# A change to a kernel

A Trainium2 kernel in raw Bass. Each change is traced through the code before it is run; then its result is given, and at the end why.

## The inputs

The reference program's inputs, by name, type and shape:

~~~text
x: float32 [3125, 32]
src: int32 [100000]
dst: int32 [100000]
edge_attr_4: float32 [100000, 4]
L0_gnn_W1: float32 [64, 64]
L0_gnn_b1: float32 [64]
L0_gnn_W2: float32 [64, 128]
L0_gnn_b2: float32 [128]
L0_gnn_W3: float32 [128, 64]
L0_gnn_b3: float32 [64]
L0_gnn_W4: float32 [64, 32]
L0_gnn_b4: float32 [32]
L2_gnn_weight: float32 [32, 32]
L2_gnn_bias: float32 [32]
L3_gnn_Wl1: float32 [32, 256]
L3_gnn_Wr1: float32 [32, 256]
L3_gnn_att1: float32 [8, 32]
L3_gnn_b1: float32 [32]
L3_gnn_g1: float32 [32]
L3_gnn_be1: float32 [32]
L3_gnn_Wl2: float32 [32, 256]
L3_gnn_Wr2: float32 [32, 256]
L3_gnn_att2: float32 [8, 32]
L3_gnn_b2: float32 [32]
L3_gnn_g2: float32 [32]
L3_gnn_be2: float32 [32]
L3_gnn_Wl3: float32 [32, 256]
L3_gnn_Wr3: float32 [32, 256]
L3_gnn_att3: float32 [8, 32]
L3_gnn_b3: float32 [32]
L3_gnn_g3: float32 [32]
L3_gnn_be3: float32 [32]
~~~

## The kernel

This version passes the check below. Parts that the changes do not touch are left out, as marked.

~~~python
from contextlib import ExitStack
import numpy as np
import concourse.bass as bass
from concourse import mybir
ALU = mybir.AluOpType
ACT = mybir.ActivationFunctionType
AX = mybir.AxisListType
F32 = mybir.dt.float32
BF16 = mybir.dt.bfloat16
I32 = mybir.dt.int32
F16 = mybir.dt.float16
P = 128
N = 3125
C = 32
E = 100000
W = -(-N // P)
LAST = N - (W - 1) * P
BLOCK = 256
BLOCKS = -(-E // BLOCK)
STEPS = -(-(BLOCKS + W - 1) // 8) * 8
SLOTS = 2 * STEPS
G = SLOTS // 8
HALF = G // 2
ROWS = 4
NO_NODE = 8191
HID = 64
H = 8
HC = H * C
LAYERS = 3
PIECES = 16
PIECE = 4
CHUNK = PIECES * PIECE
CHUNKS = SLOTS // CHUNK
Q = SLOTS // PIECES
LAG = 10
SPAN = 512
FOLD = SPAN // P
GROUPS = -(-W // FOLD)
# ... lines 39 to 44 left out
TAB = C + 3 * C // 2
ZC = HC + H
HK = C + 1
PC = H * HK
# ... lines 49 to 52 left out
def build(nc, x, edge_blocks, L0, W_gcn, b_gcn, gat, out):
    with ExitStack() as ctx:
        def sb(name, shape, dt=F32):
            return ctx.enter_context(nc.sbuf_tensor(name, shape, dt))
        def sem(name):
            return ctx.enter_context(nc.semaphore(name))
# ... lines 59 to 64 stand in the diff
        XQ = sb("XQ", [P, QUADS * P])
        T1 = XQ[:, 0:W * C].rearrange("p (w c) -> p w c", c=C)
        T2 = sb("T2", [P, W, C])
        nodecol = sb("nodecol", [P, 12, W])
        acc = sb("acc", [P, W, 272])
        idx = sb("idx", [P, SLOTS], I32)
        dloc = sb("dloc", [P, SLOTS])
        region0 = sb("region0", [P, SLOTS * H])
# ... lines 73 to 77 left out
        packed = sb("packed", [1, G], I32)
        rows = sb("rows", [P, 3, 8, TAB])
        x0_dram = nc.dram_tensor("x0_dram", [P, W * C], F32).ap()
        hot = sb("hot", [P, 2, 8, P])
        turned = sb("turned", [P, 2, 8 * P], BF16)
# ... lines 83 to 88 stand in the diff
        iota = sb("iota", [P, P])
        ones = sb("ones", [P, P])
        w1 = sb("w1", [P, P])
        w2 = sb("w2", [P, 2, P])
        w3 = sb("w3", [P, HID])
        w4 = sb("w4", [HID, C])
        bcol = sb("bcol", [P, 2])
# ... lines 96 to 112 left out
        ahead = sb("ahead", [1, 2, H, PIECES + 1])
        behind = sb("behind", [1, 2, H, PIECES + 1])
# ... lines 115 to 140 left out
        tabparts = tabf.bitcast(BF16).rearrange("p (w c) -> p w c", w=W)
# ... lines 142 to 146 left out
        step_win = accf[:, 3500:3500 + STEPS + 4]
        step_blk = accf[:, 3930:3930 + STEPS + 4]
        step_tmp = accf[:, 4360:4360 + STEPS + 4]
        o0, o1, o2 = region0[:, :], region1[:, :], region2[:, :]
        spreads = [t.rearrange("p (q r h) -> p q r h", q=Q, r=PIECES) for t in (o0, accf[:, 0:SLOTS * H])]
        blocks_i = o1[:, 0:4 * 1024].bitcast(I32).rearrange("p (g r) -> p g r", g=4)
        blocks_f = o2[:, 0:4 * 1024].rearrange("p (g r) -> p g r", g=4)
# ... lines 154 to 160 left out
        srchot = o1[:, 0:8 * (P + W)].bitcast(BF16).rearrange("p (r j c) -> p r j c", r=2, j=8)
        gone = o2[:, 4 * 1024:4 * 1024 + SLOTS]
        last = o2[:, 4 * 1024 + SLOTS:4 * 1024 + 2 * SLOTS]
        sltmp = xT[:, :, :].rearrange("p a b -> p (a b)")[:, 0:SLOTS]
        nodeT = o2[0:HID, 0:W * P]
# ... lines 166 to 171 stand in the diff
        rows4 = [rows[:, 0, :, :], rows[:, 1, :, :]] + [o0[:, 5120 + 640 * k:5120 + 640 * (k + 1)].rearrange(
            "p (j c) -> p j c", j=8) for k in range(2)]
        parts4 = [r.rearrange("p j c -> p (j c)").bitcast(BF16).rearrange("p (j c) -> p j c", j=8) for r in rows4]
        dhot = [o2[:, 1024 * k:1024 * (k + 1)].rearrange("p (j n) -> p j n", j=8) for k in range(2)]
        picked = [o2[:, 2048 + 1792 * k:2048 + 1792 * (k + 1)].rearrange("p (j g c) -> p j g c", j=8, g=GROUPS)
# ... lines 177 to 179 left out
        h1 = o1[:, 0:512]
        h2 = o1[:, 512:1536]
        h3 = o1[:, 1536:1536 + 8 * (HID + 1)].rearrange("p (j c) -> p j c", j=8)
# ... lines 183 to 188 left out
        hotb = o1[:, 2560:3584].bitcast(BF16).rearrange("p (b j n) -> p b j n", b=2, j=8)
        rowparts = [rows[:, b, :, :].rearrange("p j c -> p (j c)").bitcast(BF16).rearrange("p (j c) -> p j c", j=8)
# ... lines 191 to 200 left out
        YC = accf[:, 0:QUADS * P]
# ... lines 202 to 217 left out
        flags_turned = sem("flags_turned")
        flags_copied = sem("flags_copied")
        table_ready = sem("table_ready")
        table_stored = sem("table_stored")
        idx_made = sem("idx_made")
# ... lines 223 to 229 stand in the diff
        att_spread = sem("att_spread")
        halves_in = [sem(f"halves_in{b}") for b in range(2)]
# ... lines 232 to 235 left out
        d_made, lasts_made, e_made = sem("d_made"), sem("lasts_made"), sem("e_made")
        weight_made, fall_made, fdiag_made = sem("weight_made"), sem("fall_made"), sem("fdiag_made")
# ... lines 238 to 250 stand in the diff
        h3_summed, h3_made = sem("h3_summed"), sem("h3_made")
        agg_summed = sem("agg_summed")
        acc_added = sem("acc_added")
        src_abs, src_hot, grp_hot = sem("src_abs"), sem("src_hot"), sem("grp_hot")
        degree_step, degree_summed = sem("degree_step"), sem("degree_summed")
        r_made, r_stored = sem("r_made"), sem("r_stored")
# ... lines 257 to 261 left out
        rows_in4 = [sem(f"rows_in{q}") for q in range(4)]
# ... lines 263 to 274 left out
        xq_turned, xq_made, squared = sem("xq_turned"), sem("xq_made"), sem("squared")
        scaled, norm_turned, x_given, tab_copied = sem("scaled"), sem("norm_turned"), sem("x_given"), sem("tab_copied")
# ... lines 277 to 301 stand in the diff
        def piece_slots(g):
            c, n = g // 8, piece_of(g)
            return [CHUNK * c + PIECE * n + j for j in range(4)] + [CHUNK * c + CHUNK // 2 + PIECE * n + j for j in range(4)]
        def rows_there(l, g):
            n = l * G + g
            return rows_in3[n % 3], 16 * sum(8 - k % 2 for k in range(n % 3, n + 1, 3))
# ... lines 308 to 315 stand in the diff
        def pool_attention(pool, l):
            pool.wait_ge(table_stored, 16 * (l + 4))
            for g in range(G):
# ... lines 319 to 322 left out
                for j, s in enumerate(piece_slots(g)[0:8 - g % 2]):
                    pool.indirect_dma_start(
                        rows[:, n % 3, j, :], None, table,
                        bass.IndirectOffsetOnAxis(ap=idx[:, s:s + 1], axis=0)).then_inc(rows_in3[n % 3], 16)
        def pool_convolution(pool, pas):
            pool.wait_ge(table_stored, 16 * (pas + 1))
            for p_, g in enumerate(PLAIN):
# ... lines 330 to 332 left out
                for j in range(8):
                    pool.indirect_dma_start(
                        rows4[at % 4][:, j, :], None, table,
                        bass.IndirectOffsetOnAxis(ap=idx[:, 8 * g + j:8 * g + j + 1], axis=0)).then_inc(rows_in4[at % 4], 16)
        @block.gpsimd
        def _(pool):
# ... lines 339 to 345 left out
            pool.iota(lastmask[:, :], [[0, 1]], 0, 1, allow_small_or_imprecise_dtypes=True).then_inc(consts_made, 1)
            pool.iota(lane[:, :], [[0, 1]], 0, 1, allow_small_or_imprecise_dtypes=True).then_inc(consts_made, 1)
            pool.wait_ge(steps_made, 1)
            for g in range(4):
                pool.indirect_dma_start(
                    blocks_i[:, g, :], None, edge_blocks,
                    bass.IndirectOffsetOnAxis(ap=block_no[:, g:g + 1], axis=0)).then_inc(blocks_in, 16)
# ... lines 353 to 358 left out
        def window_of(eng, code, k):
            return nc.s_assert_within(eng.snap((code >> (5 * k)) & 31), 0, W - 1,
                                      skip_runtime_bounds_check_because="DVE clamps the windows that it packs")
        def load_windows(sp, codes, at, b):
            code = sp.value_load(codes[0:1, at], min_val=0, max_val=(1 << 20) - 1)
            for k in range(4):
                w = window_of(sp, code, k)
                sp.dma_start(xwin[:, b, k, :], table[bass.ds(w * P, P), C:TAB].bitcast(BF16)
# ... lines 367 to 386 stand in the diff
                b, c, n = g % 2, g // 8, piece_of(g)
                if l * G + g >= 2:
                    sp.wait_ge(x_made, 4 * (l * G + g - 1))
                load_windows(sp, packed2, slice(g, g + 1), b)
                for half in range(2):
                    at = 512 * (n % 2)
                    sp.dma_start(turned[:, b, 512 * half:512 * (half + 1)],
                                 turned_dram[8 * c + 4 * half + n // 2, :, at:at + 512]).then_inc(halves_in[b], 16)
            def hot_for(k):
# ... lines 396 to 398 left out
                for half in range(2):
                    at = 512 * (n % 2)
                    sp.dma_start(hot[:, b, 4 * half:4 * half + 4, :].rearrange("p j n -> p (j n)"),
                                 hot_dram[8 * c + 4 * half + n // 2, :, at:at + 512]).then_inc(hot_in[b], 16)
            def numbers_for(c):
                if c >= CHUNKS:
                    return
                at = l * CHUNKS + c
                if at >= 2:
                    sp.wait_ge(bt1_made, FOLD * (at - 1))
                first = CHUNK * c + CHUNK // 2 + 4 * PIECE + PIECE - 1
                sp.dma_start(rline1[at % 2].rearrange("p (n e) -> p n e", n=4),
                             r_dram.rearrange("a (f e) -> (a f) e", f=2)[first:first + 13:4, :].partition_broadcast(P)
                             ).then_inc(r1_in[at % 2], 16)
# ... lines 413 to 423 left out
        def sp_convolution(sp, pas):
            sp.wait_ge(table_stored, 16 * (pas + 1))
            for d, g in enumerate(DENSE):
# ... lines 427 to 434 left out
                sp.dma_start(dhot[b].rearrange("p j n -> p (j n)"), hot_dram[g, :, :]).then_inc(dhot_in[b], 16)
# ... lines 436 to 440 left out
        def _(sp):
# ... lines 442 to 446 left out
            sp.dma_start(dst_i[0:BLOCKS - full * P, full * BLOCK:(full + 1) * BLOCK],
                         edge_blocks[full * P:BLOCKS, BLOCK:2 * BLOCK]).then_inc(edges_in, 16)
            sp.dma_start(X[:, 0:W - 1, :], x[0:(W - 1) * P, :].rearrange("(w p) c -> p w c", p=P)).then_inc(x_in, 16)
            sp.dma_start(X[0:LAST, W - 1, :], x[(W - 1) * P:N, :]).then_inc(x_in, 16)
            sp.wait_ge(r_made, 1)
# ... lines 452 to 460 stand in the diff
            sp_convolution(sp, 2)
            for l in range(LAYERS):
                store_table(sp, 3 + l)
                if l == 0:
                    sp.dma_start(x0_dram, X[:, :, :].rearrange("p w c -> p (w c)")).then_inc(x0_stored, 16)
                sp_attention(sp, l)
            sp.wait_ge(x0_stored, 16)
            sp.wait_ge(bt1_made, FOLD * CHUNKS * LAYERS)
            sp.dma_start(T2[:, :, :].rearrange("p w c -> p (w c)"), x0_dram).then_inc(x0_in, 16)
            sp.wait_ge(table_ready, 4 + LAYERS)
            sp.dma_start(out[0:(W - 1) * P, :].rearrange("(w p) c -> p w c", p=P), X[:, 0:W - 1, :]).then_inc(out_stored, 16)
            sp.dma_start(out[(W - 1) * P:N, :], X[0:LAST, W - 1, :]).then_inc(out_stored, 16)
# ... lines 473 to 484 left out
        for l, (Wl, Wr, att, bias, gamma, beta) in enumerate(gat):
# ... lines 486 to 491 left out
            weights += [(attrow[l][:, :], flat.partition_broadcast(P))]
            weights += [(chan[l][q * C:(q + 1) * C, k:k + 1], v.rearrange("(p a) -> p a", a=1))
                        for q in range(4) for k, v in enumerate((bias, gamma, beta))]
            weights += [(brow[l][:, k, :], v.partition_broadcast(P)) for k, v in enumerate((bias, gamma, beta))]
# ... lines 496 to 536 stand in the diff
                n = 8 - g % 2
                act.activation(xs[:, (g // 8) % 2, g % 8, 0:n, 0:C], rows[:, (l * G + g) % 3, 0:n, 0:C], ACT.Copy).then_inc(xs_kept, 1)
            def turn(g):
                act.wait_ge(x_made, 4 * (l * G + g + 1))
                act.activation(xT[:, g % 2, :], ps[:, XT, :], ACT.Copy).then_inc(xt_ready, 1)
            def leaky(g, t):
# ... lines 543 to 545 left out
                for side in range(2):
                    act.activation(rz[g % 2][:, 2 * t + side, :], ps[:, Z + side, :], ACT.Relu).then_inc(rz_made, 1)
            def weights_of(k):
# ... lines 549 to 551 left out
                to = px[k % 2].rearrange("p (a j) c -> p a j c", a=2)
                act.activation(to[:, :, :, PC:PC + H],
                               endmax.rearrange("p (j a r) -> p a j r", j=4, a=2)[:, :, :, H * n:H * n + H],
                               ACT.Copy).then_inc(pm_made, 1)
# ... lines 556 to 606 left out
        def _(act):
# ... lines 608 to 629 left out
            for to, of in ((XQ[:, 0:512], ps[:, 2, :]), (XQ[:, 512:768], ps[:, 3, 0:256]), (XQ[0:C, 768:896], ps[0:C, 3, 256:384])):
                act.activation(to, of, ACT.Copy).then_inc(xq_made, 1)
            for l in range(LAYERS):
# ... lines 633 to 637 left out
                for n in range(YT):
                    c = min(4, 2 * W - 4 * n) * P
                    act.wait_ge(y_turned, l * YT + n + 1)
                    act.activation(yT[:, 512 * n:512 * n + c], ps[:, 1 + n % 6, 0:c], ACT.Copy).then_inc(y_copied, 1)
# ... lines 642 to 646 left out
                if l < LAYERS - 1:
                    act.wait_ge(scaled, 2 * l + 2)
# ... lines 649 to 714 stand in the diff
                d = dbase + i // 4
                b = d % 2
                pe.wait_ge(bt_made, FOLD * (d + 1))
                if 4 * dbase + i > 1:
                    pe.wait_ge(picked_made, 4 * dbase + i - 1)
                for j in range(2):
                    at = (2 * (i % 4) + j) * P
                    for k in range(FOLD):
                        n = len(range(k, W, FOLD)) * C
                        for s in range(3):
                            mm = pe.matmul(ps[:, GB + i % 2, 224 * j:224 * j + n], bt[b][:, k, at:at + P],
                                           tabparts[:, k::FOLD, (2 + s) * C:(3 + s) * C],
                                           start=(k == 0 and s == 0), stop=(k == FOLD - 1 and s == 2),
                                           skip_group_check=True)
# ... lines 729 to 776 left out
            if pas == 1:
                pe.matmul(ps[:, DEG, 0:W], zeros[:, 0:P], zeros[:, 0:W], start=False, stop=True,
                          skip_group_check=True).then_inc(degree_summed, 1)
        def pe_attention(pe, l):
            def rows_in(g):
                b = g % 2
                pe.wait_ge(xt_ready, l * G + g)
                pe.wait_ge(halves_in[b], 32 * (l * HALF + g // 2 + 1))
                pe.wait_ge(xwin_in[b], 64 * ((l + 1) * HALF + g // 2 + 1))
                pe.wait_ge(*rows_there(l, g))
                if g % 2 == 1:
                    pe.wait_ge(one_kept, (l * G + g) // 2 + 1)
                for j in range(4):
                    for s in range(3):
                        for side in range(2):
                            q, at = 64 * side, 4 * side + j
                            if at < 7 or g % 2 == 0:
                                m1 = pe.matmul(ps[q:q + C, XT, j * P:(j + 1) * P],
                                               rowparts[(l * G + g) % 3][:, at, 2 * C + s * C:2 * C + (s + 1) * C], identb[:, :],
                                               start=(s == 0), stop=(s == 2))
                            elif s == 0:
                                m3 = pe.matmul(ps[q:q + C, XT, j * P:(j + 1) * P], xs[:, (g // 8) % 2, g % 8, 7, 0:C],
                                               ident[:, :], start=True, stop=True)
                                m3.then_inc(x_made, 1)
                            m2 = pe.matmul(ps[q + C:q + 2 * C, XT, j * P:(j + 1) * P],
                                           xwin[:, b, 2 * side + j // 2, s * C:(s + 1) * C],
                                           turned[:, b, at * P:(at + 1) * P], start=(s == 0), stop=(s == 2))
                            if j == 3 and s == 2:
                                if side == 0 or g % 2 == 0:
                                    m1.then_inc(x_made, 1)
                                m2.then_inc(x_made, 1)
# ... lines 808 to 823 left out
            def logits(pair):
                m = pair[0] % 8 // 2
                pe.wait_ge(rz_made, 4 * (l * G + pair[1]) + 4)
                for t in range(2):
                    for g in pair:
                        for side in range(2):
                            at = 64 * side + 32 * (g % 2)
                            pe.matmul(ps[at:at + 32, LG, :], attblk[l][:, t, (3 - m) * H:(7 - m) * H],
                                      rz[g % 2][:, 2 * t + side, :], start=False, stop=(m == 3 and t == 1),
                                      skip_group_check=True).then_inc(l_summed, 1)
            def read_one(g):
                c, m = g // 8, g % 8 // 2
                at = l * CHUNKS + c
                pe.wait_ge(bt1_made, FOLD * (at + 1))
                if l * G + g > 1:
                    pe.wait_ge(one_picked, (l * G + g) // 2)
                for k in range(FOLD):
                    cols = len(range(k, W, FOLD)) * C
                    for s in range(3):
                        mm = pe.matmul(ps[:, AG, 272:272 + cols], bt1[at % 2][:, k, m, :],
                                       tabC[:, k::FOLD, s * C:(s + 1) * C], start=(k == 0 and s == 0),
                                       stop=(k == FOLD - 1 and s == 2), skip_group_check=True)
                mm.then_inc(one_read, 1)
# ... lines 847 to 942 left out
        def pe_attention_out(pe, l):
# ... lines 944 to 952 left out
            for n in range(YT):
# ... lines 954 to 960 left out
                for k in range(4 * n, min(4 * n + 4, 2 * W)):
                    w, t = k // 2, k % 2
                    to = ps[:, 1 + n % 6, (k % 4) * P:(k % 4 + 1) * P]
# ... lines 964 to 978 left out
            for i in range(QUADS):
                mm = pe.transpose(ps[:, 3 + i // 4, (i % 4) * P:(i % 4 + 1) * P], YC[:, i * P:(i + 1) * P], ident[:, :])
                if i in (3, QUADS - 1):
# ... lines 982 to 993 stand in the diff
            pe.wait_ge(blocks_floated, 1)
# ... lines 995 to 1002 left out
            for n in range(2 * Q // 4):
                spread = spreads[n // (Q // 4)].rearrange("p q r h -> p q (r h)")
                if n >= 8:
                    pe.wait_ge(flags_copied, n - 7)
# ... lines 1007 to 1009 left out
            pe.wait_ge(flags_copied, 2 * Q // 4)
# ... lines 1011 to 1028 left out
        def wide(ap, cols):
            return ap.unsqueeze(2).broadcast_to([ap.shape[0], ap.shape[1], cols])
        def down(ap, k):
            return ap.unsqueeze(1).broadcast_to([ap.shape[0], k, ap.shape[1]])
        @block.vector
        def _(v):
# ... lines 1035 to 1039 left out
            def tt(o, a, b, op):
                link(v.tensor_tensor(o, a, b, op))
            def ts(o, a, s1, s2, op0, op1=ALU.bypass):
                link(v.tensor_scalar(o, a, s1, s2, op0, op1))
            def stt(o, a, s_, b, op0, op1):
                link(v.scalar_tensor_tensor(o, a, s_, b, op0, op1))
            def cp(o, a):
                link(v.tensor_copy(o, a))
# ... lines 1048 to 1069 left out
            def give_table(of, first=False):
# ... lines 1071 to 1073 left out
                else:
                    v.sem_inc(x_given, 1)
                cp(hi, of)
                tt(T2[:, :, :], of, hi, ALU.subtract)
                cp(mid, T2[:, :, :])
                tt(lo, T2[:, :, :], mid, ALU.subtract)
                v.sem_inc(table_ready, 1)
# ... lines 1081 to 1100 stand in the diff
            v.memset(X[:, W - 1, :], 0.0).then_inc(x_zeroed, 1)
            v.memset(zeros[:, :], 0.0).then_inc(zeros_made, 1)
# ... lines 1103 to 1107 left out
            v.sem_inc(counts_made, 1)
            before, blk0, blk1, steps, some = (win[:, k, :] for k in range(1, 6))
# ... lines 1110 to 1137 left out
            v.sem_inc(steps_made, 1)
            ts(step_tmp, step_win, float(W - 1), None, ALU.min)
            quad = step_tmp[0:1, 0:STEPS].rearrange("p (g k) -> p g k", k=4)
            code = win[0:1, :, :].rearrange("p a b -> p (a b)")[:, 0:G]
# ... lines 1142 to 1147 left out
            for b in range(2):
                code = codes[:, b, :, :]
# ... lines 1150 to 1154 left out
            for g in range(4):
                cp(blocks_f[:, g, :], blocks_i[:, g, :])
            v.sem_inc(blocks_floated, 1)
# ... lines 1158 to 1163 stand in the diff
                for r, to in enumerate((src, dstf, prevf, nextf)):
                    v.wait_ge(slots_turned, 2 * g + r // 2 + 1)
# ... lines 1166 to 1176 left out
            for flag, to in ((prevf, spreads[0]), (last, spreads[1])):
                of = flag.rearrange("p (c r q) -> p c q r", c=CHUNKS, r=PIECES)
                to = to.rearrange("p (c q) r h -> p c q r h", c=CHUNKS)
# ... lines 1180 to 1182 left out
            v.sem_inc(flags_spread, 1)
            cp(idx[:, :], src)
            v.sem_inc(idx_made, 1)
# ... lines 1186 to 1192 left out
            ts(slint, slint, 9, None, ALU.arith_shift_right)
            cp(grp, slint)
            ones_of = grp.rearrange("p (c a b m j) -> p c a b m j", c=CHUNKS, a=2, b=2, m=4)[:, :, 1, 1, :, PIECE - 1]
            for c in range(CHUNKS):
# ... lines 1197 to 1202 stand in the diff
                tt(at, at, w1less[q * C:(q + 1) * C, :], ALU.subtract)
            ts(lastmask[:, :], lastmask[:, :], float(LAST), None, ALU.is_lt)
            cp(identb[:, :], ident[:, :])
# ... lines 1206 to 1210 left out
            v.sem_inc(weights_made, 1)
            v.wait_ge(x_in, 32)
            give_table(X[:, :, :], True)
            v.wait_ge(table_stored, 16)
# ... lines 1215 to 1243 stand in the diff
            ts(most, count, 1.0, None, ALU.max)
            link(v.reciprocal(inv, most))
            cp(rs, most)
            ts(empty[:, :], count, 0.0, -BIG, ALU.is_equal, ALU.mult)
# ... lines 1248 to 1258 left out
            def gcn(pas):
# ... lines 1260 to 1263 left out
                def found(g):
                    code = v.value_load(packed[0:1, g:g + 1], min_val=0, max_val=(1 << 20) - 1)
# ... lines 1266 to 1296 left out
                windows = {}
# ... lines 1298 to 1404 left out
            def attention(l):
                def found(k):
                    code = v.value_load(packed2[0:1, k:k + 1], min_val=0, max_val=(1 << 20) - 1)
# ... lines 1408 to 1626 left out
    rows = [_np.concatenate([src, _np.zeros(pad, src.dtype)]), _np.concatenate([dst, none[1:]]),
            _np.concatenate([none[:1], dst, none[1:]])[:-1], _np.concatenate([dst[1:], none])]
# ... lines 1629 to 1639 left out
~~~

## The check

Each version is built for the chip and then run in the instruction-level simulator with its race detector on. The run must end, and the outputs must be finite and agree with the reference within bounds. A version can fail by a data race, a semaphore race, a deadlock, NaN or inf, wrong values, a read of memory that it has not written, or a refusal by the build. The simulator fills memory that was never written with NaN and refuses most reads of bytes that still belong to an earlier tile.

## Change 1, to the kernel above

~~~diff
--- before.py
+++ after.py
@@ -59,6 +59,7 @@
         ps = ctx.enter_context(nc.psum_tensor("ps", [P, 8, 512], F32))
         table = nc.dram_tensor("table", [W * P, TAB], F32).ap()
         turned_dram = nc.dram_tensor("turned_dram", [G, P, 8 * P], BF16).ap()
+        d_dram = nc.dram_tensor("d_dram", [STEPS, BLOCK], F16).ap()
         r_dram = nc.dram_tensor("r_dram", [STEPS, BLOCK], F16).ap()
         hot_dram = nc.dram_tensor("hot_dram", [G, P, 8 * P], F32).ap()
         X = sb("X", [P, W, C])
@@ -83,6 +84,7 @@
         xwin = sb("xwin", [P, 2, 4, 3 * C], BF16)
         gmask = sb("gmask", [P, 2, 8, GROUPS])
         lanes = sb("lanes", [P, FOLD])
+        below = sb("below", [P, 4])
         xT = sb("xT", [P, 2, 512])
         ident = sb("ident", [P, P])
         identb = sb("identb", [P, P], BF16)
@@ -166,6 +168,15 @@
         grp = src
         r_int = T1[:, :, :].rearrange("p w c -> p (w c)")[:, 0:BLOCK].bitcast(I32)
         r_half = rows[:, 2, :, :].rearrange("p j c -> p (j c)").bitcast(F16)[:, 0:4 * BLOCK].rearrange("p (g r) -> p g r", g=4)
+        d_half = rows[:, 1, :, :].rearrange("p j c -> p (j c)").bitcast(F16)[:, 0:4 * BLOCK].rearrange("p (g r) -> p g r", g=4)
+        tab0 = o0[:, 0:W * 48].bitcast(BF16).rearrange("p (w c) -> p w c", w=W)
+        cand0 = o0[:, 1200:1200 + GROUPS * C].rearrange("p (g c) -> p g c", g=GROUPS)
+        bt0 = [o0[:, 1424 + 2048 * k:1424 + 2048 * (k + 1)].bitcast(BF16).rearrange("p (k n e) -> p k n e", k=FOLD, n=8)
+               for k in range(2)]
+        rline0 = [o0[:, 5520 + 512 * k:5520 + 512 * (k + 1)].bitcast(F16) for k in range(2)]
+        one0 = o0[:, 6544:6544 + 2 * C].rearrange("p (b c) -> p b c", b=2)
+        dline = [o1[:, 2560 + 512 * k:2560 + 512 * (k + 1)].bitcast(F16) for k in range(2)]
+        spanhot0 = o2[:, 5760:5760 + G * GROUPS // 2].bitcast(BF16).rearrange("p (s g) -> p s g", s=G)
         rline = [o0[:, 512 * k:512 * (k + 1)].bitcast(F16) for k in range(2)]
         bt = [o0[:, 1024 + 2048 * k:1024 + 2048 * (k + 1)].bitcast(BF16).rearrange("p (k e) -> p k e", k=FOLD)
               for k in range(2)]
@@ -223,7 +234,11 @@
         gathered = [sem(f"gathered{b}") for b in range(2)]
         rows_in3 = [sem(f"rows_in3_{b}") for b in range(3)]
         x0_stored, x0_in = sem("x0_stored"), sem("x0_in")
-        hot_made, hotb_made = sem("hot_made"), sem("hotb_made")
+        hot_made = sem("hot_made")
+        d_in = [sem(f"d_in{b}") for b in range(2)]
+        r0_in = [sem(f"r0_in{b}") for b in range(2)]
+        bt0_made, one0_read, one0_picked, one0_kept = sem("bt0_made"), sem("one0_read"), sem("one0_picked"), sem("one0_kept")
+        x0_made, tab0_kept = sem("x0_made"), sem("tab0_kept")
         hot_stored = [sem(f"hot_stored{b}") for b in range(2)]
         hot_in = [sem(f"hot_in{q}") for q in range(2)]
         firsts_made, firsts_spread = sem("firsts_made"), sem("firsts_spread")
@@ -238,13 +253,10 @@
         weight_turned, lasts_turned, endmax_copied = sem("weight_turned"), sem("lasts_turned"), sem("endmax_copied")
         fall_spread = sem("fall_spread")
         pm_made, att_summed, att_added = sem("pm_made"), sem("att_summed"), sem("att_added")
-        hot_turned = sem("hot_turned")
         turned_made = sem("turned_made")
         turned_stored = [sem(f"turned_stored{b}") for b in range(2)]
         turned_in = [sem(f"turned_in{b}") for b in range(2)]
         xwin_in = [sem(f"xwin_in{b}") for b in range(2)]
-        xd_summed = sem("xd_summed")
-        x_turned = sem("x_turned")
         xT_copied = sem("xT_copied")
         h1_summed, h1_made = sem("h1_summed"), sem("h1_made")
         h2_summed, h2_made = sem("h2_summed"), sem("h2_made")
@@ -277,25 +289,6 @@
         h3_biased, linked = sem("h3_biased"), sem("linked")
         out_stored = sem("out_stored")
         block = ctx.enter_context(nc.Block())
-        def pipelined(eng, both, front, back):
-            front(0, 0)
-            with eng.Fori(0, HALF - 1) as i:
-                both((i, 1), (i, 0))
-                both((i + 1, 0), (i, 1))
-            both((HALF - 1, 1), (HALF - 1, 0))
-            back(HALF - 1, 1)
-        def pipelined_by_three(eng, steps):
-            end = HALF - 1
-            steps((0, 0), None, None, None)
-            steps((0, 1), (0, 0), None, None)
-            steps((1, 0), (0, 1), (0, 0), None)
-            with eng.Fori(0, HALF - 2) as i:
-                steps((i + 1, 1), (i + 1, 0), (i, 1), (i, 0))
-                steps((i + 2, 0), (i + 1, 1), (i + 1, 0), (i, 1))
-            steps((end, 1), (end, 0), (end - 1, 1), (end - 1, 0))
-            steps(None, (end, 1), (end, 0), (end - 1, 1))
-            steps(None, None, (end, 1), (end, 0))
-            steps(None, None, None, (end, 1))
         n_gat = {3 + l: l for l in range(LAYERS)}
         def piece_of(g):
             return 4 * (g % 2) + g % 8 // 2
@@ -308,8 +301,9 @@
         def pool_edges(pool):
             pool.wait_ge(table_stored, 16)
             for g in range(G):
-                pool.wait_ge(x_turned, g + 1)
-                for j in range(8):
+                if g >= 2:
+                    pool.wait_ge(x0_made, g - 1)
+                for j in range(7):
                     pool.indirect_dma_start(
                         rows[:, g % 2, j, :], None, table,
                         bass.IndirectOffsetOnAxis(ap=idx[:, 8 * g + j:8 * g + j + 1], axis=0)).then_inc(gathered[g % 2], 16)
@@ -367,20 +361,50 @@
                              ).then_inc(xwin_in[b], 16)
         def sp_pass0(sp):
             sp.wait_ge(table_stored, 16)
-            def front(i, b):
-                sp.wait_ge(xd_summed, 2 * i + b + 1)
-                load_windows(sp, packed, bass.ds(2 * i + b, 1), b)
-            def back(i, b):
-                sp.wait_ge(turned_made, 2 * i + b + 1)
-                sp.wait_ge(hot_made, 2 * i + b + 1)
-                sp.dma_start(turned_dram[bass.ds(2 * i + b, 1), :, :].rearrange("a p c -> (a p) c"),
-                             turned[:, b, :]).then_inc(turned_stored[b], 16)
-                sp.dma_start(hot_dram[bass.ds(2 * i + b, 1), :, :].rearrange("a p c -> (a p) c"),
-                             hot[:, b, :, :].rearrange("p j n -> p (j n)")).then_inc(hot_stored[b], 16)
-            pipelined(sp, lambda f, k: (front(*f), back(*k)), front, back)
+            sp.wait_ge(r_stored, 128)
+            def numbers_for(g):
+                if g >= G:
+                    return
+                b = g % 2
+                if g >= 2:
+                    sp.wait_ge(turned_made, g - 1)
+                sp.dma_start(dline[b], d_dram[4 * g:4 * g + 4, :].rearrange("a r -> (a r)").partition_broadcast(P)
+                             ).then_inc(d_in[b], 16)
+            def sources_for(c):
+                if c >= CHUNKS:
+                    return
+                if c >= 2:
+                    sp.wait_ge(bt0_made, FOLD * (c - 1))
+                first = CHUNK * c + 7
+                sp.dma_start(rline0[c % 2].rearrange("p (n e) -> p n e", n=8),
+                             r_dram.rearrange("a (f e) -> (a f) e", f=2)[first:first + 57:8, :].partition_broadcast(P)
+                             ).then_inc(r0_in[c % 2], 16)
+            def windows_for(g):
+                if g >= G:
+                    return
+                if g >= 2:
+                    sp.wait_ge(x0_made, g - 1)
+                load_windows(sp, packed, slice(g, g + 1), g % 2)
+            def stores_for(g):
+                b = g % 2
+                sp.wait_ge(turned_made, g + 1)
+                sp.dma_start(turned_dram[g, :, :], turned[:, b, :]).then_inc(turned_stored[b], 16)
+                sp.wait_ge(hot_made, g + 1)
+                sp.dma_start(hot_dram[g, :, :], hot[:, b, :, :].rearrange("p j n -> p (j n)")).then_inc(hot_stored[b], 16)
+            sources_for(0)
+            for g in range(2):
+                numbers_for(g)
+                windows_for(g)
+            sources_for(1)
+            for g in range(G):
+                numbers_for(g + 2)
+                stores_for(g)
+                windows_for(g + 2)
+                if g % 8 == 5:
+                    sources_for(g // 8 + 2)
             for b in range(2):
-                sp.wait_ge(turned_stored[b], 16 * (HALF + 1))
-                sp.wait_ge(hot_stored[b], 16 * (HALF + 1))
+                sp.wait_ge(turned_stored[b], 16 * HALF)
+                sp.wait_ge(hot_stored[b], 16 * HALF)
         def sp_attention(sp, l):
             sp.wait_ge(table_stored, 16 * (l + 4))
             def rows_for(g):
@@ -452,9 +476,9 @@
             for g in range(4):
                 ns = min(P, STEPS - P * g)
                 sp.dma_start(r_dram[P * g:P * g + ns, :], r_half[0:ns, g, :]).then_inc(r_stored, 16)
+                sp.dma_start(d_dram[P * g:P * g + ns, :], d_half[0:ns, g, :]).then_inc(r_stored, 16)
             store_table(sp, 0)
             sp_pass0(sp)
-            sp.wait_ge(r_stored, 64)
             store_table(sp, 1)
             sp_convolution(sp, 1)
             store_table(sp, 2)
@@ -496,41 +520,16 @@
             weights += [(wstk[l][q * C:(q + 1) * C, t, :], Wl[:, (4 * t + q) * C:(4 * t + q + 1) * C])
                         for q in range(4) for t in range(2)]
         def act_pass0(act):
-            def front(i, b):
-                g = 2 * i + b
-                act.wait_ge(hot_turned, g + 1)
-                act.wait_ge(turned_stored[b], 16 * (i + 1))
-                act.activation(turned[:, b, :], ps[:, 0:2, :].rearrange("p k c -> p (k c)"), ACT.Copy
-                               ).then_inc(turned_made, 1)
-            def front2(i, b):
-                act.wait_ge(x_turned, 2 * i + b + 3)
-                act.activation(xT[:, b, :], ps[:, 3, :], ACT.Copy).then_inc(xT_copied, 1)
-            def widen(i, b, again):
-                g = 2 * i + b
-                act.wait_ge(hotb_made, g + 1)
-                if again:
-                    act.wait_ge(agg_summed, g - 1)
-                act.wait_ge(hot_stored[b], 16 * (i + 1))
-                act.activation(hot[:, b, :, :], hotb[:, b, :, :], ACT.Copy).then_inc(hot_made, 1)
-            def back(i, b):
-                g = 2 * i + b
-                act.wait_ge(h1_summed, g + 1)
-                act.activation(h1, ps[:, 4, :], ACT.Relu, bias=bcol[:, 0:1]).then_inc(h1_made, 1)
-            def back2(i, b):
-                g = 2 * i + b
-                act.wait_ge(h2_summed, g + 1)
-                act.activation(h2, ps[:, 5:7, :].rearrange("p k c -> p (k c)"), ACT.Relu, bias=bcol[:, 1:2]
-                               ).then_inc(h2_made, 1)
-            def steps(ahead, f, k, behind):
-                if k:
-                    back(*k)
-                    back2(*k)
-                if f:
-                    front2(*f)
-                    widen(*f, behind is not None)
-                if ahead:
-                    front(*ahead)
-            pipelined_by_three(act, steps)
+            for s in range(G + 1):
+                if s > 0:
+                    act.wait_ge(h1_summed, s)
+                    act.activation(h1, ps[:, 4, :], ACT.Relu, bias=bcol[:, 0:1]).then_inc(h1_made, 1)
+                    act.wait_ge(h2_summed, s)
+                    act.activation(h2, ps[:, 5:7, :].rearrange("p k c -> p (k c)"), ACT.Relu, bias=bcol[:, 1:2]
+                                   ).then_inc(h2_made, 1)
+                if s < G:
+                    act.wait_ge(x0_made, s + 1)
+                    act.activation(xT[:, s % 2, :], ps[:, 0, :], ACT.Copy).then_inc(xT_copied, 1)
         def act_attention(act, l):
             def keep(g):
                 act.wait_ge(*rows_there(l, g))
@@ -649,66 +648,77 @@
                     for p_, a, b in ((P, 0, 768), (C, 768, 896)):
                         act.activation(XQ[0:p_, a:b], YC[0:p_, a:b], ACT.Identity, bias=chan[l][0:p_, 2:3]).then_inc(xq_made, 1)
             act_root(act, 5 + LAYERS)
-        def pe_dst_rows(pe, b, bank):
-            for j in range(8):
-                q = 64 * (j % 2) + C
-                for s in range(3):
-                    mm = pe.matmul(ps[q:q + C, bank, (j // 2) * P:(j // 2 + 1) * P],
-                                   xwin[:, b, j // 2, s * C:(s + 1) * C], turned[:, b, j * P:(j + 1) * P],
-                                   start=(s == 0), stop=(s == 2))
-            mm.then_inc(xd_summed, 1)
-        def pe_src_rows(pe, b, bank):
-            for j in range(8):
-                q = 64 * (j % 2)
-                for s in range(3):
-                    mm = pe.matmul(ps[q:q + C, bank, (j // 2) * P:(j // 2 + 1) * P],
-                                   rowparts[b][:, j, 2 * C + s * C:2 * C + (s + 1) * C], identb[:, :],
-                                   start=(s == 0), stop=(s == 2))
-            mm.then_inc(x_turned, 1)
         def pe_pass0(pe):
-            def front_a(i, b):
-                pe.wait_ge(hotb_made, 2 * i + b + 1)
-                for j in range(8):
-                    mm = pe.matmul(ps[:, j // 4, (j % 4) * P:(j % 4 + 1) * P], hotb[:, b, j, :], identb[:, :],
+            def read_one(g):
+                c, n = g // 8, g % 8
+                pe.wait_ge(bt0_made, FOLD * (c + 1))
+                if g > 0:
+                    pe.wait_ge(one0_picked, g)
+                for k in range(FOLD):
+                    cols = len(range(k, W, FOLD)) * C
+                    for s in range(3):
+                        mm = pe.matmul(ps[:, 1, 0:cols], bt0[c % 2][:, k, n, :], tab0[:, k::FOLD, s * C:(s + 1) * C],
+                                       start=(k == 0 and s == 0), stop=(k == FOLD - 1 and s == 2), skip_group_check=True)
+                mm.then_inc(one0_read, 1)
+            def rows_in(g):
+                b = g % 2
+                pe.wait_ge(xT_copied, g)
+                pe.wait_ge(turned_made, g + 1)
+                pe.wait_ge(xwin_in[b], 64 * (g // 2 + 1))
+                pe.wait_ge(gathered[b], 112 * (g // 2 + 1))
+                pe.wait_ge(one0_kept, g + 1)
+                for i in range(4):
+                    for s in range(3):
+                        for j in (2 * i, 2 * i + 1):
+                            q, at = 64 * (j % 2), slice(i * P, (i + 1) * P)
+                            if j < 7:
+                                pe.matmul(ps[q:q + C, 0, at], rowparts[b][:, j, 2 * C + s * C:2 * C + (s + 1) * C],
+                                          identb[:, :], start=(s == 0), stop=(s == 2))
+                            elif s == 0:
+                                pe.matmul(ps[q:q + C, 0, at], one0[:, b, :], ident[:, :], start=True, stop=True)
+                            mm = pe.matmul(ps[q + C:q + 2 * C, 0, at], xwin[:, b, i, s * C:(s + 1) * C],
+                                           turned[:, b, j * P:(j + 1) * P], start=(s == 0), stop=(s == 2))
+                mm.then_inc(x0_made, 1)
+            def first_layer(g):
+                pe.wait_ge(xT_copied, g + 1)
+                pe.matmul(ps[:, 4, :], w1[:, :], xT[:, g % 2, :], start=True, stop=True).then_inc(h1_summed, 1)
+            def second_layer(g):
+                pe.wait_ge(h1_made, g + 1)
+                for q in range(2):
+                    mm = pe.matmul(ps[:, 5 + q, :], w2[64 * q:64 * q + 64, q, :], h1[64 * q:64 * q + 64, :],
                                    start=True, stop=True)
-                mm.then_inc(hot_turned, 1)
-            def front_b(i, b):
-                pe.wait_ge(turned_made, 2 * i + b + 1)
-                pe.wait_ge(xwin_in[b], 64 * (i + 1))
-                pe_dst_rows(pe, b, 3)
-            def front_c(i, b):
-                pe.wait_ge(gathered[b], 128 * (i + 1))
-                pe_src_rows(pe, b, 3)
-            def back_a(i, b):
-                g = 2 * i + b
-                pe.wait_ge(xT_copied, g + 1)
-                pe.matmul(ps[:, 4, :], w1[:, :], xT[:, b, :], start=True, stop=True).then_inc(h1_summed, 1)
-            def back_b(i, b):
-                pe.wait_ge(h1_made, 2 * i + b + 1)
-                for q in range(2):
-                    mm = pe.matmul(ps[:, 5 + q, :], w2[:, q, :], h1, start=True, stop=True)
                 mm.then_inc(h2_summed, 1)
-            def back_c(i, b):
-                pe.wait_ge(h2_made, 2 * i + b + 1)
+            def third_layer(g):
+                pe.wait_ge(h2_made, g + 1)
                 for j in range(8):
                     at = (j % 2) * 512 + (j // 2) * P
                     mm = pe.matmul(ps[:, 7, j * HID:(j + 1) * HID], h2[:, at:at + P], w3[:, :], start=True, stop=True)
                 mm.then_inc(h3_summed, 1)
-            def back_d(i, b):
-                pe.wait_ge(h3_made, 2 * i + b + 1)
-                pe.wait_ge(hot_made, 2 * i + b + 1)
-                pe.wait_ge(acc_added, 8 * i + 4 * b + 1)
+            def sums(g):
+                pe.wait_ge(h3_made, g + 1)
+                pe.wait_ge(hot_made, g + 1)
+                pe.wait_ge(acc_added, 4 * g)
                 for j in range(8):
                     k = j // 2
-                    mm = pe.matmul(ps[:, 2, k * (HID + 1):(k + 1) * (HID + 1)], hot[:, b, j, :], h3[:, j, :],
+                    mm = pe.matmul(ps[:, 2, k * (HID + 1):(k + 1) * (HID + 1)], hot[:, g % 2, j, :], h3[:, j, :],
                                    start=(j % 2 == 0), stop=(j % 2 == 1))
                 mm.then_inc(agg_summed, 1)
-            def steps(ahead, f, k, behind):
-                for step, group in ((back_a, k), (front_b, f), (back_d, behind), (back_b, k), (front_c, f),
-                                    (front_a, ahead), (back_c, k)):
-                    if group:
-                        step(*group)
-            pipelined_by_three(pe, steps)
+            pe.wait_ge(tab0_kept, 1)
+            read_one(0)
+            read_one(1)
+            for s in range(G + 2):
+                if 0 <= s - 1 < G:
+                    first_layer(s - 1)
+                if s + 2 < G:
+                    read_one(s + 2)
+                if s >= 2:
+                    sums(s - 2)
+                if 0 <= s - 1 < G:
+                    second_layer(s - 1)
+                if s < G:
+                    rows_in(s)
+                if 0 <= s - 1 < G:
+                    third_layer(s - 1)
         def pe_convolution(pe, pas):
             base, dbase = (pas - 1) * NP, (pas - 1) * ND
             def read(i):
@@ -982,12 +992,6 @@
                     mm.then_inc(norm_turned, 1)
         @block.tensor
         def _(pe):
-            pe.sem_inc(xd_summed, 2)
-            pe.sem_inc(x_turned, 2)
-            for b in range(2):
-                pe.sem_inc(turned_stored[b], 16)
-                pe.sem_inc(hot_stored[b], 16)
-            pe.sem_inc(acc_added, 1)
             pe.wait_ge(consts_made, 7)
             pe.wait_ge(counts_made, 1)
             pe.matmul(ps[:, 0, 0:W - 1], ones[:, :], win[:, 0, 1:W], start=True, stop=True).then_inc(counts_summed, 1)
@@ -1081,20 +1085,6 @@
             def out_parts():
                 return [(slice(0, 16), ps[:, 7, :].rearrange("p (w c) -> p w c", c=C)),
                         (slice(16, W), ps[:, 0, 0:(W - 16) * C].rearrange("p (w c) -> p w c", c=C))]
-            def make_hot(i, b, to, made, line=iota[:, :]):
-                v.tensor_tensor(to[:, b, :, :], wide(dloc[:, bass.ds(16 * i + 8 * b, 8)], P),
-                                down(line, 8), ALU.is_equal).then_inc(made, 1)
-            def add_steps(pas, i, b, banks, cols, between=()):
-                g = pas * G + 2 * i + b
-                code = v.value_load(packed[0:1, bass.ds(2 * i + b, 1)], min_val=0, max_val=(1 << 20) - 1)
-                windows = [window_of(v, code, k) for k in range(4)]
-                v.wait_ge(agg_summed, g + 1)
-                for k, w in enumerate(windows):
-                    at = acc[:, bass.ds(w, 1), 0:cols].rearrange("p a c -> p (a c)")
-                    v.wait_ge(acc_added, 4 * g + k + 1)
-                    v.tensor_tensor(at, at, banks[k], ALU.add).then_inc(acc_added, 1)
-                    if k < len(between):
-                        between[k]()
             for t in [w1[:, :], w2[:, :, :]] + [w[:, :, :] for w in wcat] + [w[:, :, :] for w in attblk] + [w[:, :] for w in linblk]:
                 v.memset(t, 0.0).then_inc(weights_zeroed, 1)
             v.memset(dst_i[:, (BLOCKS // P) * BLOCK:], NO_NODE).then_inc(x_zeroed, 1)
@@ -1158,6 +1148,9 @@
             for g in range(4):
                 ts(r_int, blocks_i[:, g, 0:BLOCK], SPAN - 1, None, ALU.bitwise_and)
                 cp(r_half[:, g, :], r_int)
+            ts(below[:, :], step_win[:, STEPS:STEPS + 4], -float(P), None, ALU.mult)
+            for g in range(4):
+                ts(d_half[:, g, :], blocks_f[:, g, BLOCK:2 * BLOCK], below[:, g:g + 1], None, ALU.add)
             v.sem_inc(r_made, 1)
             for g in range(4):
                 ns = min(P, STEPS - P * g)
@@ -1197,6 +1190,7 @@
                 tt(spanhot[:, 4 * c:4 * c + 4, :], wide(ones_of[:, c, :], GROUPS), down(iota[:, 0:GROUPS], 4), ALU.is_equal)
             for k in range(FOLD):
                 ts(lanes[:, k:k + 1], lane[:, 0:1], float(P * k), None, ALU.add)
+            tt(spanhot0, wide(grp.rearrange("p (g j) -> p g j", j=8)[:, :, 7], GROUPS), down(iota[:, 0:GROUPS], G), ALU.is_equal)
             v.wait_ge(weights_in, 16 * len(weights))
             for q in (1, 3):
                 at = w1[q * C:(q + 1) * C, (q // 2) * HID:(q // 2 + 1) * HID]
@@ -1215,29 +1209,79 @@
             v.wait_ge(flags_copied, 2 * Q // 4)
             link(v.memset(acc[:, :, 0:HID + 1], 0.0))
             link(v.memset(h3[:, :, HID:HID + 1], 1.0))
-            def bias0(i, b):
-                g = 2 * i + b
+            cp(ps[:, 3, 0:P], iota[:, :])
+            v.tensor_copy(tab0, tabparts[:, :, 2 * C:5 * C]).then_inc(tab0_kept, 1)
+            def turned0(g):
+                b = g % 2
+                v.wait_ge(d_in[b], 16 * (g // 2 + 1))
+                if g >= 2:
+                    v.wait_ge(x0_made, g - 1)
+                    v.wait_ge(turned_stored[b], 16 * (g // 2))
+                v.tensor_scalar(turned[:, b, :], dline[b], lanes[:, 0:1], None, ALU.is_equal).then_inc(turned_made, 1)
+            def hot0(g):
+                b = g % 2
+                if g == 0:
+                    v.wait_ge(tab0_kept, 1)
+                if g >= 2:
+                    v.wait_ge(agg_summed, g - 1)
+                    v.wait_ge(hot_stored[b], 16 * (g // 2))
+                v.tensor_tensor(hot[:, b, :, :], wide(dloc[:, 8 * g:8 * g + 8], P), down(ps[:, 3, 0:P], 8),
+                                ALU.is_equal).then_inc(hot_made, 1)
+            def stationary0(c, k):
+                if k == 0:
+                    v.wait_ge(r0_in[c % 2], 16 * (c // 2 + 1))
+                    if c >= 2:
+                        v.wait_ge(one0_read, 8 * (c - 1))
+                v.tensor_scalar(bt0[c % 2][:, k, :, :].rearrange("p n e -> p (n e)"), rline0[c % 2], lanes[:, k:k + 1],
+                                None, ALU.is_equal).then_inc(bt0_made, 1)
+            def pick0(g):
+                v.wait_ge(one0_read, g + 1)
+                if g > 0:
+                    v.wait_ge(one0_kept, g)
+                v.tensor_tensor(cand0, ps[:, 1, 0:GROUPS * C].rearrange("p (g c) -> p g c", g=GROUPS),
+                                wide(spanhot0[:, g, :], C), ALU.mult).then_inc(one0_picked, 1)
+                v.wait_ge(one0_picked, g + 1)
+                if g >= 2:
+                    v.wait_ge(x0_made, g - 1)
+                v.tensor_reduce(one0[:, g % 2, :], cand0.rearrange("p g c -> p c g"), AX.X, ALU.add).then_inc(one0_kept, 1)
+            def bias0(g):
                 v.wait_ge(h3_summed, g + 1)
+                if g > 0:
+                    v.wait_ge(agg_summed, g)
                 v.tensor_tensor(h3[:, :, 0:HID], ps[:, 7, :].rearrange("p (j c) -> p j c", j=8),
                                 down(b3row[:, :], 8), ALU.add).then_inc(h3_biased, 1)
                 v.wait_ge(h3_biased, g + 1)
                 v.tensor_scalar(h3[:, :, 0:HID], h3[:, :, 0:HID], 0.0, None, ALU.max).then_inc(h3_made, 1)
-            def steps0(ahead, f, k, behind):
-                if ahead:
-                    if k:
-                        v.wait_ge(hot_turned, 2 * ahead[0] + ahead[1] - 1)
-                        v.wait_ge(hot_made, 2 * ahead[0] + ahead[1] - 1)
-                    make_hot(*ahead, hotb, hotb_made)
-                if behind:
-                    add0(*behind)
-                if k:
-                    bias0(*k)
-            def add0(i, b):
-                add_steps(0, i, b, [ps[:, 2, k * (HID + 1):(k + 1) * (HID + 1)] for k in range(4)], HID + 1)
-            pipelined_by_three(v, steps0)
-            v.wait_ge(acc_added, 4 * G + 1)
+            def add0(g):
+                code = v.value_load(packed[0:1, g:g + 1], min_val=0, max_val=(1 << 20) - 1)
+                windows = [window_of(v, code, k) for k in range(4)]
+                v.wait_ge(agg_summed, g + 1)
+                for k, w in enumerate(windows):
+                    at = acc[:, bass.ds(w, 1), 0:HID + 1].rearrange("p a c -> p (a c)")
+                    if g + k > 0:
+                        v.wait_ge(acc_added, 4 * g + k)
+                    v.tensor_tensor(at, at, ps[:, 2, k * (HID + 1):(k + 1) * (HID + 1)], ALU.add).then_inc(acc_added, 1)
+            turned0(0)
+            for k in range(FOLD):
+                stationary0(0, k)
+            pick0(0)
+            pick0(1)
+            for s in range(G + 2):
+                if s >= 2:
+                    bias0(s - 2)
+                if s + 1 < G:
+                    turned0(s + 1)
+                if s + 2 < G:
+                    pick0(s + 2)
+                if s >= 2:
+                    add0(s - 2)
+                if s < G:
+                    hot0(s)
+                if 2 <= s % 8 < 6 and s // 8 + 1 < CHUNKS:
+                    stationary0(s // 8 + 1, s % 8 - 2)
+            v.wait_ge(acc_added, 4 * G)
             for b in range(2):
-                v.wait_ge(hot_stored[b], 16 * (HALF + 1))
+                v.wait_ge(hot_stored[b], 16 * HALF)
             v.sem_inc(small_asked, 1)
             count, most, inv, rs, dis, out_rs = (nodecol[:, k, :] for k in (0, 1, 3, 4, 5, 7))
             cp(count, acc[:, :, HID])
~~~

### Trace

1. Hunks in diff order.
 - `d_dram` and `below` are added.
 - New views. In `o0`: `tab0` 0:1200, `cand0` 1200:1424, `bt0` 1424:5520, `rline0` 5520:6544, `one0` 6544:6608. In `o1`: `dline` 2560:3584. In `o2`: `spanhot0` 5760:6124. In `rows[:,1]`: `d_half`.
 - Semaphores: `d_in`, `r0_in`, `bt0_made`, `one0_*`, `x0_made` and `tab0_kept` are added; `hotb_made`, `hot_turned`, `xd_summed` and `x_turned` are removed. The two pipelining helpers go.
 - Pool gathers 7 slots per group, gated by `x0_made`.
 - SP pass 0 is unrolled. The `r_stored` wait moves to its start, with value 128, and eight stores replace four.
 - ACT pass 0 keeps only h1, h2 and xT.
 - PE pass 0 uses bank 0 for rows, 1 for the slot read, 2 for sums, 4 to 7 for the layers. The priming increments go.
 - Vector makes `d_half`, `spanhot0`, a copy of iota in bank 3, `turned`, `hot`, `bt0`, the picks and the additions.

2. Sizes. STEPS=416, SLOTS=832, G=104, HALF=52, CHUNKS=13, GROUPS=7. `o0` has 832*8=6656 columns, so 6608 fits. `bt0` has 2048 words = 4096 bf16 = 4*8*128. `rline0` and `dline` have 512 words = 1024 f16. For c=12, `first`=775 and rows 775, 783, ..., 831 exist of 832. `d_half` needs 1024 f16 and 640 words give 1280. The shapes close.

3. Do the numbers survive f16? The local destination is `dst - 128*window`. A match needs 0 to 127, exact in f16. A far value may round, but stays far from the lanes. `r_half` holds 0 to 511. Nothing is lost.

4. PE row-group rules. `w2[64*q:64*q+64, q, :]` and `h1[64*q:64*q+64, :]` start at the same partition, 0 or 64, and write separate banks 5 and 6. In `rows_in`, j even writes partitions 0:32 and 32:64, j odd 64:96 and 96:128, so the interleaved `start` flags lie in different quadrants. The `j == 7` fp32 identity matmul stands alone in its quadrant; earlier sums there have already stopped. Legal.

5. Counts on the gathers. Seven DMAs of 16 give 112 per group, and PE waits `112 * (g // 2 + 1)`. For g=2, Pool waits `x0_made >= 1`, after group 0's reads of the same buffer. For g=103 it waits 102. Agrees.

6. Can the new pipeline stall? At s=2 PE runs `first_layer(1)`, `read_one(4)`, `sums(0)`. `sums(0)` needs `h3_made` 1 from vector's `bias0(0)`, first in vector's step 2, needing `h3_summed` 1 from PE step 1. `read_one(4)` needs `one0_picked` 4, from `pick0(3)` at vector step 1. `hot0(2)` needs `agg_summed` 1, from `sums(0)`. `rows_in(2)` needs `turned_made` 3 and `one0_kept` 3, both made by vector step 1. At a middle trip, s=10: `stationary0(2,0)` waits `one0_read >= 8`, long met; `read_one(16)` at s=14 needs `bt0_made` 12, complete at s=13. At s=105 only `sums(103)`, `bias0(103)` and `add0(103)` remain. SP's `numbers_for(g+2)` waits `turned_made >= g+1`, which needs nothing later from SP. No cycle shows.

7. Removed primes. `acc_added` no longer starts at 1, and the end wait is `4 * G`; `turned_stored` and `hot_stored` end at `16 * HALF`. Whether later passes count `acc_added` in omitted lines, so that a base shift there matters, cannot be checked from the print.

8. Bank 3 hosts an iota copy by vector, with `hot0` reading it. Is anyone else in bank 3? ACT's flag copies are behind `v.wait_ge(flags_copied, 2 * Q // 4)`, just before, and pass 0 no longer puts PE there. `tab0` at `o0[0:1200]` is likewise written by vector after that wait, so vector's own new `o0` writes are ordered behind the flag turning.

9. The same question for SP: what orders its DMA into `rline0` = `o0[:, 5520:6544]`? `spreads[0]` is all of `o0`, written by vector before `v.sem_inc(flags_spread, 1)`. PE then reads it in `for n in range(2 * Q // 4)`; trips n=0 to 12 cover `spreads[0]`, 512 columns each, so n=10 (5120:5632), n=11 and n=12 (6144:6656) touch `rline0`. PE finishes only as ACT copies: n=12 needs `flags_copied >= 5`.

10. SP's chain to `sources_for(0)` is `wait r_made`, store r and d, `store_table(sp, 0)`, `wait table_stored 16`, `wait r_stored 128`, then the DMA at once. `store_table` presumably follows `table_ready`, from `give_table(X[:, :, :], True)`. On vector that call comes before `v.wait_ge(table_stored, 16)`, and `flags_copied` is waited for only after that. The printed vector lines between `flags_spread` and `give_table` wait for `weights_in` and `x_in`, neither of which follows PE's flag turns. Thus no printed edge runs from PE's reads of `o0` to SP's write into it. `sources_for(1)` fills the other half, 6032:6544, just as freely. The old pass 0 had no SP DMA into `o0`; `rline` comes in later passes. This is an unordered read and write of the same SBUF bytes.

11. A second place: `d_half` in `rows[:, 1]`. SP's d stores read it, signalling `r_stored`. Pool's gather for g=1 writes `rows[:, 1]` with no `x0_made` wait, after `table_stored >= 16` only. The table store is issued after the d stores, but the Trainium skill's DMA page says completion is not FIFO on one issuing engine, and that one DMA's semaphore says nothing of another's data. SP waits for `r_stored` 128, but Pool does not follow that wait. `r_half` sat in `rows[:, 2]`, which pass 0 never gathers into, so the hazard is new.

12. `dline` in `o1[2560:3584]` overlaps `blocks_i`. Vector's reads of it precede `r_made`, and SP follows that. Pool's block gathers were awaited before those reads. Closes. `spanhot0` starts at 5760, where `last` ends; its other neighbours are in omitted lines.

13. Weighing. Values, counts and progress look sound. Two accesses lack an edge: SP's `rline0` DMA against PE's reads of `spreads[0]`, and Pool's gather into `rows[:, 1]` against the d stores. An omitted wait inside `store_table` or `pool_edges`' callers could close one of them; the printed lines close neither. Both come early in pass 0, ahead of any output. The forecast is a data race.

Verdict before the run: it fails with a data race (chance of passing: 14 in 100).

### Result

The version failed with a data race.

~~~text
RaceCondition: Single-core race (core 0)
WRITE(region0) without proper synchronization with prior op READ(region0) which is PE instruction #77, but this WRITE is only synchronized with PE instructions through #33. The current op is SDMA packets on HWDGE queue of SP (qSPDynamicHW) engines 0,1,2,3,4,5,6,7,8,9,10,11,12,13,14,15 (#13 on engine 0).
Prior Instruction I-50810 :  PE Matmult out=[dt.float32@ps_set+1408:[[4096, 128], [1, 128]]] in=[dt.float32@ident_set:[[128, 128], [1, 128]], dt.float32@region0_set+5504:[[6656, 128], [1, 128]]] start_tensor_calc=True stop_tensor_calc=True is_transpose=True tile_size=(128, 128) tile_position=(0, 0)  update:S[flags_turned]++1
Current Instruction I-12971 :  SP DMACopy wait:S[r_stored]>=128 out=[dt.float16@region0_set+11040:[[13312, 128], [128, 8], [1, 128]]] in=[dt.float16@r_dram_set+896:[[0, 128], [1024, 8], [1, 128]]] queue=qSPDynamicHW mode=Copy oob_is_err=True cce_op=AluOpType.bypass single_packet=False ant_dge_precooked=True  update:S[r0_in0]+=16
~~~

## Trying a fix

Steps 9 and 10 found this fault. PE instruction #77 reads `region0` at 5504, inside `rline0`, while the SP write at f16 offset 11040, column 5520, waits only for `r_stored`. SP needs all 26 `flags_copied`; step 11's gather needs `r_stored` 128 on Pool.

~~~diff
--- before.py
+++ after.py
@@ -300,4 +300,5 @@
             return rows_in3[n % 3], 16 * sum(8 - k % 2 for k in range(n % 3, n + 1, 3))
         def pool_edges(pool):
+            pool.wait_ge(r_stored, 128)
             pool.wait_ge(table_stored, 16)
             for g in range(G):
@@ -363,4 +364,5 @@
             sp.wait_ge(table_stored, 16)
             sp.wait_ge(r_stored, 128)
+            sp.wait_ge(flags_copied, 2 * Q // 4)
             def numbers_for(g):
                 if g >= G:
~~~

Vector already waits for the same 26 `flags_copied`, so the count is reachable, and it puts PE's reads of `region0` before both `rline0` loads. The eight stores give `r_stored` 128 before Pool overwrites `rows[:, 1]`. The flag turns need nothing from pass 0, so no new cycle shows. The remaining risk is a hidden fault: a left-out count on `acc_added` or `hot_stored`, an overlapping view, or a reader of eight gathers. The printed pipeline counts recount correctly. Chance of passing: 77 in 100.

The patched version passed the check.

The run confirms that the two waits together pass the check; a chip was not tried. The SP wait cures the reported race. The read that the message names is not wholly "inside `rline0`": it covers columns 5504 to 5631 and overlaps `rline0` from column 5520 on. "SP needs all 26" overstates what PE's reads ask for: trips n=0 to 12 read `spreads[0]`, so 13 copies would put those reads before the loads into `rline0`. The rest of that count is added order. The need for the Pool wait is not proven. That wait also holds Pool's first gather, into `rows[:, 0]`.

## Why change 1 failed

The rule is from the Trainium skill's architecture page: engines run in parallel and synchronize only through semaphores. Vector's `v.wait_ge(flags_copied, 2 * Q // 4)` comes after `give_table(X[:, :, :], True)`, so the table that SP stores gives SP no order behind the turns. Before the change the printed pass 0 had no SP load into `o0`. The change's new vector writes into `o0` come behind vector's own wait, but its first two new SP loads do not. On a chip (not run) a load landing early would replace flags still to be turned.

The trace in hindsight. The forecast was right. Steps 9 and 10 decided it: 512 columns per trip, and an SP chain that never follows the turns. Step 10 rested on a guess about `store_table` ("presumably follows `table_ready`") and on left-out vector lines; the message settles that none supplies the edge.

Step 11 named a second place, Pool's gather into `rows[:, 1]` against the `d_dram` stores. The message does not report it, and the patched version adds a Pool wait there. Step 11 also reads the DMA page too broadly. The page's case is a later DMA on one engine (k = 1) against an earlier one on sixteen, and it also says that each engine's increment lands only after every earlier write from that engine. A table store spread over all 16 engines would therefore cover the earlier d stores. `store_table` is left out, so the print does not show whether it is spread so. The wait on `r_stored` 128 makes the order independent of that.

Whether later passes count `acc_added` stays unseen in the print; the passing run reports no fault from it.

To carry over. When a change places a DMA destination in a reused scratch region, list every engine's last read and last write of those columns and find the wait on the issuing queue that puts each of them before the DMA. A wait on another engine counts only if the issuing queue waits on something that comes after it.
